# A change to a kernel

A Trainium2 kernel in raw Bass. Each change is traced through the code before it is run; then its result is given, and at the end why.

## The inputs

The reference program's inputs, by name, type and shape:

~~~text
x: float32 [12500, 64]
src: int32 [400000]
dst: int32 [400000]
edge_attr_16: float32 [400000, 16]
edge_type_16: int32 [400000]
L0_gnn_weight: float32 [16, 64, 64]
L1_gnn_W_l: float32 [64, 64]
L1_gnn_b_l: float32 [64]
L1_gnn_W_r: float32 [64, 64]
L1_gnn_W_e: float32 [16, 64]
L1_gnn_b_e: float32 [64]
~~~

## The kernel

This version passes the check below. Parts that the changes do not touch are left out, as marked.

~~~python
from contextlib import ExitStack
import concourse.bass as bass
from concourse import mybir
ALU = mybir.AluOpType
ACT = mybir.ActivationFunctionType
AX = mybir.AxisListType.X
F32 = mybir.dt.float32
I32 = mybir.dt.int32
U32 = mybir.dt.uint32
BF16 = mybir.dt.bfloat16
P = 128
G = 5
NG = 5
K = G * NG
WIN = 128
TB = 7
EPS = 1e-5
WD = 2
GRAIN = 16
WU = 4
def gnn_two_layers(nc, x, src, dst, edge_attr, edge_type, w_rel, w_l, b_l, w_r, w_e, b_e, out):
    N, D = x.shape
    E = src.shape[0]
    R = w_rel.shape[0]
    A = edge_attr.shape[1]
    S = E // (P * K)
    NT = -(-N // P)
    NN = NT * P
    FULL = N // P
    PART = N - FULL * P
    WB = P // WD
    UB = WB // WU
    HW = NT * WD
    RUNS = E // GRAIN
    MAXRUN = RUNS - P // GRAIN
    RS, RB = NG, NG - 1
# ... lines 37 to 43 stand in the diff
    M0 = D + 1 + A
    HALF = R * D // 2
    assert S * P * K == E and NB * TB == NT and NB % 2 == 0 and HALF == 512
    assert FULL == NT - 1 and S <= P and WIN == P and ROUNDS * RS == S and ROUNDS * RB == NT + 2 and D == WB
    FP, FR = 125, RUNS // 125
    HC = 5
    assert FP * FR == RUNS and FR % (2 * HC) == 0
    table0 = nc.dram_tensor("rel_table", (NN * R, D), F32, kind="Internal").ap()
    table1 = nc.dram_tensor("y_table", (NN, D), F32, kind="Internal").ap()
    runs = nc.dram_tensor("edge_runs", (RUNS, 2, P), I32, kind="Internal").ap()
    counts = [nc.dram_tensor(f"counts{h}", (NT // 2 * P, NT * P), BF16, kind="Internal").ap() for h in range(2)]
    with ExitStack() as ctx:
# ... lines 56 to 61 left out
        x_sb = sb("x_sb", [P, NT, D])
        work = sb("work", [P, 3 * NT * D // 2])
        idx, rel, last = (work[:, i * S * K:(i + 1) * S * K].rearrange("p (s k) -> p s k", k=K) for i in range(3))
        idx = idx.bitcast(I32)
        y3 = work[:, :].bitcast(BF16).rearrange("p (t c) -> p t c", t=NT)
# ... lines 67 to 84 left out
        wrel = sb("wrel", [P, R, D])
        wcomb = sb("wcomb", [P, 2, D])
        bl = sb("bl", [P, D])
# ... lines 88 to 91 left out
        cen, sqr, hb = (batch[:, i] for i in range(3))
        inv_cnt = sb("inv_cnt", [P, NT])
        bidx = sb("bidx", [WB, NT + 2], I32)
        bstage = sb("bstage", [WB, 1], I32)
        wbase = sb("wbase", [WB, 1])
        iota_h = sb("iota_h", [P, HW], BF16)
        hist = sb("hist", [WB, NT])
        tot = sb("tot", [NT, WB])
# ... lines 100 to 112 left out
        hTs = cols1
        h12, h33 = (msg_flat[:, i * TB * P:(i + 1) * TB * P].bitcast(BF16).rearrange(
# ... lines 115 to 120 left out
        hoh = oh_flat[0:FP, o:o + HC * (WB + NT)].bitcast(BF16).rearrange("p (b k c) -> p b k c", b=2, k=HC)
        bc = oh_flat[:, 2 * TB * P + HC * (WB + NT):2 * TB * P + HC * (WB + NT) + 2 * P].rearrange(
            "p (b n) -> p b n", b=2)
        cols0 = cols1
        wrel_flat = wrel[:, :, :].rearrange("p r d -> p (r d)")
        erows = wrel_flat[0:WB, 0:2 * P].bitcast(I32).rearrange("p (q e) -> p q e", q=2)
        keys = wrel_flat[0:WB, 2 * P:4 * P].rearrange("p (q e) -> p q e", q=2)
        etmp = wrel_flat[0:WB, 4 * P:7 * P].bitcast(I32).rearrange("p (q e) -> p q e", q=3)
# ... lines 129 to 132 left out
        cblk = sum1[:, 0:NT * P].bitcast(BF16).rearrange("p (b t n) -> p b t n", b=2, t=NT)
        cblk_f = sum1[:, 0:NT * P].bitcast(BF16).rearrange("p (b c) -> p b c", b=2)
        ps = ctx.enter_context(nc.psum_tensor("ps", [P, 8, 512], F32))
# ... lines 136 to 142 left out
        s_x = sem("s_x")
        s_wrel = sem("s_wrel")
# ... lines 145 to 171 left out
        s_rel1 = sem("s_rel1")
        s_out = sem("s_out")
        s_sent = [sem(f"s_sent{h}") for h in range(2)]
        def family(prefix, names):
            return {n: sem(f"{prefix}_{n}") for n in names}
        NSTEPS = 6
        NORM = ["sum", "cen", "sq", "var", "std", "rstd", "norm"]
        FA = family("table", NORM + ["hT", "relu", "first", "rest", "second", "under", "rest2", "third", "rows", "actout", "dveout"])
# ... lines 180 to 186 stand in the diff
        cstored = [sem(f"cstored{h}") for h in range(2)]
        cloaded = [sem(f"cloaded{q}") for q in range(4)]
        tstored = [sem(f"tstored{b}") for b in range(TB)]
        ystored = [sem(f"ystored{b}") for b in range(2)]
        LY = [family(f"ly{n}", ["free", "staged", "oh", "win", "acc", "attr", "attr_used"]) for n in range(2)]
        got = [[sem(f"got{n}_{g}") for g in range(NG)] for n in range(2)]
        block = ctx.enter_context(nc.Block())
        xv, outv = (v[0:FULL * P, :].rearrange("(t p) d -> p t d", p=P) for v in (x, out))
# ... lines 195 to 200 left out
        def n_from(n, least):
            return not isinstance(n, int) or n >= least
        def before_end(n, ahead):
            return not isinstance(n, int) or n + ahead < NB
        def is_dense(eng):
            return eng.value_load(flag[0:1, 0:1], min_val=0, max_val=1)
        def for_steps(eng, body, before=None, need_first=False):
            with eng.Fori(0, S) as s:
                t0 = eng.value_load(steps[0:1, bass.ds(s, 1), 0], min_val=0, max_val=MOST)
                t1 = eng.value_load(steps[0:1, bass.ds(s, 1), 1], min_val=1, max_val=MOST)
                first = None
                if need_first:
                    first = eng.value_load(steps[0:1, bass.ds(s, 1), 2], min_val=0, max_val=N - 1)
                if before:
                    before(s, t0)
                with eng.Fori(t0, t1) as t:
                    body(s, t, t0, first)
        def rounds(body):
            def run(eng):
                body(0)
                with eng.Fori(1, ROUNDS - 1) as i:
# ... lines 222 to 224 left out
        def units_of(c):
            return [(v // UB, v % UB) for v in range(RU) if v * RG // RU == c]
        def has_block(i, k):
            return not isinstance(i, int) or i * RB + k >= 2
# ... lines 229 to 233 left out
        def batches(eng, body):
            for n in range(2):
                body(n, n)
            with eng.Fori(1, NB // 2 - 1) as i:
                body(i * 2, 0)
                body(i * 2 + 1, 1)
            for n in range(NB - 2, NB):
                body(n, n % 2)
        def blocks(eng, body):
            for b in range(2):
                body(b, b)
            with eng.Fori(1, NT // 2) as i:
# ... lines 246 to 251 left out
        def tiles(v, n):
            return v[:, bass.ds(n * TB, TB), :]
        def node_cols(v, r0, r1, n):
            return v[r0:r1, bass.ds(n * TB * P, TB * P)].rearrange("r (t p) -> r t p", p=P)
        def tile_cols(b, h, c):
            return ps[:, 4 * b + 2 * h:4 * b + 2 * h + 2, :].rearrange("p q c -> p (q c)")[:, 0:TB * P].rearrange(
                "p (t c) -> p t c", c=P)[:, :, 0:c]
        def spread(v):
            return v.unsqueeze(2).broadcast_to([P, TB, D])
# ... lines 261 to 263 left out
        def gather_group(pool, ly, got, table, t, g):
            pool.wait_ge(ly["staged"], t * NG + (g + 1))
# ... lines 266 to 277 left out
        def stage_group(ly, s, t, g, eng, copy):
            eng.wait_ge(ly["free"], t * NG + (g + 1))
            copy(istage[:, g * G:g * G + G], slots(idx, s, g)).then_inc(ly["staged"], 1)
        def window_group(dve, ly, rows, s, t, g):
            dve.wait_ge(ly["free"], t * NG + (g + 1))
            if rows > D:
                if g == 0:
                    dve.wait_ge(ly["attr"], (t + 1) * 16)
                nc.vector.tensor_tensor(
                    msg[:, g * G:g * G + G, D + 1:M0], attr[:, g * G:g * G + G, :],
                    slots(last, s, g).unsqueeze(2).broadcast_to([P, G, A]), ALU.mult).then_inc(ly["attr_used"], 1)
            nc.vector.tensor_tensor(
                onehot[:, g * G:g * G + G, :], iota_w[:, :].unsqueeze(1).broadcast_to([P, G, WIN]),
                slots(rel, s, g).unsqueeze(2).broadcast_to([P, G, WIN]), ALU.is_equal).then_inc(ly["oh"], 1)
        def add_window(dve, ly, sums, rows, t, at, bank=0):
# ... lines 293 to 295 left out
            nc.vector.tensor_tensor(acc, acc, ps[0:rows, bank, 0:WIN], ALU.add).then_inc(ly["acc"], 1)
        def windows(dve, ly, sums, rows):
# ... lines 298 to 300 left out
            def step(s, t, t0, first):
# ... lines 302 to 306 left out
                nc.vector.tensor_scalar(iota_w[:, :], iota_w[:, :], float(WIN), None, ALU.add).then_inc(ly["win"], 1)
                add_window(dve, ly, sums, rows, t, nc.s_assert_within(
                    first + (t - t0) * WIN, 0, NN, skip_runtime_bounds_check_because=
                    "the windows of a superblock start at most at its last node"))
            for_steps(dve, step, before, need_first=True)
        def general_gathers(pool, ly, got, table):
            def step(s, t, t0, first):
                for g in range(NG):
                    gather_group(pool, ly, got, table, t, g)
            for_steps(pool, step)
        def general_products(pe, ly, got, rows):
            def step(s, t, t0, first):
# ... lines 319 to 321 left out
            for_steps(pe, step)
        def norm_step(dve, f, n, h, k):
            xin = tiles(x_sb, n)
            if k == 0:
                dve.nop(nofuse=True)
                nc.vector.tensor_reduce(stat[:, h, 0, :], xin, AX, ALU.add).then_inc(f["sum"], 1)
            if k == 1:
                dve.wait_ge(f["sum"], n + 1)
                if f is FB and n_from(n, 2):
                    dve.wait_ge(ystored[h], (n - h) * 8)
                nc.vector.scalar_tensor_tensor(out=cen[:, h], in0=spread(stat[:, h, 0, :]), scalar=-1.0 / D, in1=xin,
                                               op0=ALU.mult, op1=ALU.add).then_inc(f["cen"], 1)
            if k == 2:
                dve.wait_ge(f["cen"], n + 1)
                if f is FB and n_from(n, 2):
                    dve.wait_ge(f["hT"], n - 1)
                nc.vector.tensor_tensor(sqr[:, h], cen[:, h], cen[:, h], ALU.mult).then_inc(f["sq"], 1)
            if k == 3:
                dve.wait_ge(f["sq"], n + 1)
                nc.vector.tensor_reduce(stat[:, h, 1, :], sqr[:, h], AX, ALU.add).then_inc(f["var"], 1)
            if k == 4:
                dve.wait_ge(f["std"], n + 1)
                nc.vector.reciprocal(stat[:, h, 1, :], stat[:, h, 2, :]).then_inc(f["rstd"], 1)
            if k == 5:
                dve.wait_ge(f["rstd"], n + 1)
                if f is FA and n_from(n, 2):
                    dve.wait_ge(f["hT"], n - 1)
                if f is FA:
                    nc.vector.tensor_tensor(twice[:, h], cen[:, h].unsqueeze(2).broadcast_to([P, TB, 2, D]),
                                            stat[:, h, 1, :].unsqueeze(2).unsqueeze(3).broadcast_to([P, TB, 2, D]),
                                            ALU.mult).then_inc(f["norm"], 1)
                else:
                    nc.vector.tensor_tensor(hb[:, h], cen[:, h], spread(stat[:, h, 1, :]),
                                            ALU.mult).then_inc(f["norm"], 1)
        def normalise(dve, f, n, h):
            for k in range(NSTEPS):
                norm_step(dve, f, n, h, k)
        def deviation(act, f, n, h):
            act.wait_ge(f["var"], n + 1)
            nc.scalar.activation(stat[:, h, 2, :], stat[:, h, 1, :], ACT.Sqrt, bias=eps[:, 0:1],
                                 scale=1.0 / D).then_inc(f["std"], 1)
        @block.gpsimd
        def _(pool):
# ... lines 365 to 376 left out
            for b in range(TB):
                pool.wait_ge(tstored[b], 16 * NB)
            nc.gpsimd.memset(msg[:, :, CNT:CNT + 1], 1.0).then_inc(s_ones, 1)
            dense = is_dense(pool)
            def gather_runs(b):
                pool.wait_ge(FK["staged"], b + 1)
                pool.nop(nofuse=True)
                pool.indirect_dma_start(
                    erows.rearrange("p q e -> p (q e)"), None, runs.rearrange("r q e -> r (q e)"),
                    bass.IndirectOffsetOnAxis(ap=bstage[:, 0:1].bitcast(U32), axis=0)).then_inc(got_runs, 16)
            with pool.If(dense > 0):
                def gather_round(i):
                    for c in range(RG):
# ... lines 390 to 393 left out
                        for k, u in units_of(c):
                            if u == GATHER_AT and has_block(i, k + 1):
                                gather_runs(i * RB + k)
# ... lines 397 to 400 left out
            with pool.If(dense > 0):
                pool.nop(nofuse=True)
            with pool.Else():
                for b in range(2):
                    pool.wait_ge(ystored[b], 8 * NB)
                pool.wait_ge(s_rel1, 1)
                general_gathers(pool, LY[1], got[1], table1)
        @block.sync
# ... lines 409 to 419 stand in the diff
            sp.dma_start(wcomb[D + 1:M0, 0], w_e).then_inc(s_w, 16)
            sp.dma_start(bl[:, :], b_l.rearrange("(a d) -> a d", a=1).broadcast_to([P, D])).then_inc(s_w, 16)
            def store_rows(n, h):
                for t in range(TB):
                    sp.wait_ge(FA["actout"], n * TB + (t + 1))
                    sp.wait_ge(FA["dveout"], n * TB + (t + 1))
                    sp.dma_start(t0v[:, bass.ds(n * TB + t, 1), :].rearrange("p t c -> p (t c)"),
                                 tbuf[:, t].rearrange("p h c -> p (h c)")).then_inc(tstored[t], 16)
            batches(sp, store_rows)
            def load_attr(s, t, t0=None, first=None):
                sp.wait_ge(LY[0]["attr_used"], t * NG + 1)
                sp.dma_start(attr[:, :, :].rearrange("p k a -> p (k a)"),
                             attrv[bass.ds(s, 1)].rearrange("s p c -> (s p) c")).then_inc(LY[0]["attr"], 16)
            sp.wait_ge(s_plan, 1)
# ... lines 434 to 441 stand in the diff
                with sp.Fori(0, S) as s:
# ... lines 443 to 450 stand in the diff
                sp.wait_ge(FB["y"], n + 1)
                sp.dma_start(tiles(t1v, n), cen[:, h]).then_inc(ystored[h], 16)
# ... lines 453 to 459 stand in the diff
                sp.wait_ge(FB["ylow"], NB)
                sp.wait_ge(s_end, 1)
                sp.dma_start(idx, edges(src)).then_inc(s_src1, 16)
                sp.wait_ge(FB["cols"], NB)
                sp.dma_start(dst_i, edges(dst)).then_inc(s_dst1, 16)
        @block.scalar
        def _(act):
            act.dma_start(dst_i, edges(dst)).then_inc(s_dst, 16)
            act.wait_ge(s_nfill, 1)
            act.dma_start(nxt[:, 0:S - 1], dst[K:K + (S - 1) * P * K].rearrange("(s p k) -> p s k", p=P, k=K)[:, :, 0:1]
                          .rearrange("p s k -> p (s k)"), allow_slow_non_contiguous=True).then_inc(s_nxt, 16)
            act.dma_start(nxt[0:P - 1, S - 1:S], dst[K + (S - 1) * P * K:E].rearrange("(p k) -> p k", k=K)[:, 0:1],
# ... lines 472 to 477 stand in the diff
                act.dma_start(runs[MAXRUN:MAXRUN + 1, q, :], v[E - P:E].rearrange("(r e) -> r e", r=1)).then_inc(s_runs, 16)
            act.wait_ge(s_fill, 7)
            def table_batch(n, h):
                act.wait_ge(FA["hT"], n + 1)
                nc.scalar.activation(hTs[:, h], tile_cols(0, h, P), ACT.Relu).then_inc(FA["relu"], 1)
                act.wait_ge(FA["relu"], n + 1)
                if n_from(n, 2):
                    act.wait_ge(FA["rows"], (n - 1) * TB)
                nc.scalar.copy(h12[:, h], hTs[:, h]).then_inc(FA["first"], 1)
                take_rows(n - 1, 1 - h, n, h)
            def take_rows(m, q, n, h):
                for t in range(TB):
                    if n_from(m, 0):
                        act.wait_ge(FA["rows"], m * TB + (t + 1))
                        if n_from(m, 1):
                            act.wait_ge(tstored[t], m * 16)
                        nc.scalar.copy(tbuf[:, t, 0], ps[:, 4 + 2 * ((q + t) % 2), :]).then_inc(FA["actout"], 1)
                    if t == 3 and before_end(n, 1):
                        deviation(act, FA, n + 1, 1 - h)
            deviation(act, FA, 0, 0)
            batches(act, table_batch)
            take_rows(NB - 1, 1, NB, 0)
            act.wait_ge(s_plan, 1)
            dense = is_dense(act)
            def write_unit(b, h, u):
                if u == 0 and n_from(b, 2):
                    act.wait_ge(cstored[h], (b - h) * 8)
                act.wait_ge(FU["done"], b * UB + (u + 1))
                nc.scalar.copy(
                    cblk[:, h, :, u * WU * WD:(u + 1) * WU * WD].rearrange("p t (w d) -> p w t d", d=WD),
                    unit_cols(u).rearrange("p w (t d) -> p w t d", d=WD)).then_inc(FU["out"], 1)
                if u == UB - 1:
                    act.wait_ge(FU["out"], b * UB + UB)
                    act.dma_start(counts_of(b, h), cblk_f[:, h]).then_inc(cstored[h], 16)
            def write_round(i):
                for c in range(RG):
# ... lines 514 to 517 left out
                    for k, u in units_of(c):
                        if has_block(i, k):
                            write_unit(i * RB + k - 2, k % 2, u)
            with act.If(dense > 0):
                for b in range(TB):
                    act.wait_ge(tstored[b], 16 * NB)
# ... lines 524 to 529 left out
            def take_cols(n, h):
                if n_from(n, 2):
                    act.wait_ge(FB["base"], n - 1)
                nc.scalar.copy(cols0[0:M0, h], node_cols(sum0, 0, M0, n)).then_inc(FB["cols"], 1)
            def put_back(n, h):
                act.wait_ge(FB["hT"], n + 1)
                nc.scalar.activation(cols0[CNT:CNT + 1, h], cols0[CNT:CNT + 1, h], ACT.Sign).then_inc(FB["sign"], 1)
                nc.scalar.copy(cols0[0:D, h], tile_cols(1, h, P)[0:D]).then_inc(FB["back"], 1)
            def take_y(n, h):
                act.wait_ge(FB["base"], n + 1)
                nc.scalar.copy(cen[:, h], tile_cols(0, h, P)[:, :, D:2 * D]).then_inc(FB["y"], 1)
                nc.scalar.copy(y3[:, bass.ds(n * TB, TB), 0:D], tile_cols(0, h, P)[:, :, D:2 * D]).then_inc(FB["yhi"], 1)
            def mid_batch(n, h):
                if n_from(n, 1):
                    put_back(n - 1, 1 - h)
                deviation(act, FB, n, h)
                if not isinstance(n, int) or n < NB - 1:
                    take_cols(n + 1, 1 - h)
                if n_from(n, 1):
                    take_y(n - 1, 1 - h)
                act.wait_ge(FB["norm"], n + 1)
                nc.scalar.activation(sqr[:, h], hb[:, h], ACT.Relu).then_inc(FB["h"], 1)
            take_cols(0, 0)
            batches(act, mid_batch)
            put_back(NB - 1, 1)
# ... lines 555 to 565 stand in the diff
                act.wait_ge(s_sent[1], 16)
            act.dma_start(out[FULL * P:N, :], x_sb[0:PART, FULL]).then_inc(s_out, 16)
            act.wait_ge(s_out, 16)
            dense = is_dense(act)
            with act.If(dense > 0):
                act.wait_ge(s_sent[0], 16 * (NT // 2))
                act.nop(nofuse=True)
            with act.Else():
                act.nop(nofuse=True)
        @block.tensor
        def _(pe):
            def hist_step(c, q, first=False, end=False):
                pe.wait_ge(s_hoh, c + 1)
                for k in range(HC):
                    mm = pe.matmul(ps[0:WB, 7, 0:NT], hoh[:, q, k, 0:WB], hoh[:, q, k, WB:WB + NT],
                                   start=(k == 0 and first), stop=(k == HC - 1 and end))
                mm.then_inc(s_hmm, 1)
            HS = FR // HC
            hist_step(0, 0, first=True)
            hist_step(1, 1)
            with pe.Fori(1, HS // 2 - 1) as i:
# ... lines 587 to 591 left out
            pe.matmul(ps[0:NT, 6, 0:WB], hist[:, :], ones[0:WB, 0:WB], start=True, stop=True).then_inc(s_tot, 1)
            pe.wait_ge(s_totc, 1)
            pe.matmul(ps[0:WB, 5, 0:NT], upper[0:WB, 0:WB], hist[:, :], start=True, stop=False)
            pe.matmul(ps[0:WB, 5, 0:NT], tot[:, :], upper[0:NT, 0:NT], start=False, stop=True).then_inc(s_begin, 1)
# ... lines 596 to 608 left out
            def rel_rows(n, h):
                pe.wait_ge(FA["third"], n + 1)
                for t in range(TB):
                    if n_from(n, 1) or t >= 2:
                        pe.wait_ge(FA["actout"], n * TB + (t - 1))
                        pe.wait_ge(FA["dveout"], n * TB + (t - 1))
                    for q in range(2):
                        bank, half = ps[:, 4 + 2 * ((h + t) % 2) + q, :], slice(q * HALF, (q + 1) * HALF)
                        for r in range(3):
                            pe.matmul(bank, h12[:, h, t, :], wpart[:, r, half], start=(r == 0), stop=False)
                        pe.matmul(bank, h33[:, h, t, :], wpart[:, 3, half], start=False, stop=False)
                        mm = pe.matmul(bank, h33[0:D, h, t, :], wpart[0:D, 2, half], start=False, stop=True)
                    mm.then_inc(FA["rows"], 1)
            def table_batch(n, h):
                pe.wait_ge(FA["norm"], n + 1)
                if n_from(n, 2):
                    pe.wait_ge(FA["relu"], n - 1)
                pe.nop(nofuse=True)
                for t in range(TB):
                    mm = pe.transpose(tile_cols(0, h, P)[:, t, :], twice[:, h, t].rearrange("p q d -> p (q d)"),
                                      ident[:, :])
                mm.then_inc(FA["hT"], 1)
                if n_from(n, 1):
                    rel_rows(n - 1, 1 - h)
            batches(pe, table_batch)
            rel_rows(NB - 1, 1)
            dense = is_dense(pe)
            def count_unit(b, u):
                pe.wait_ge(FU["onehots"], b * UB + (u + 1))
                if n_from(b, 1) or u >= 2:
                    pe.wait_ge(FU["out"], b * UB + (u - 1))
                for w in range(WU):
                    mm = pe.matmul(unit_cols(u)[:, w, :], oh_lo[:, u % 4, w, :], oh_hi[:, u % 4, w, :],
                                   start=True, stop=True)
                mm.then_inc(FU["done"], 1)
            with pe.If(dense > 0):
                def product_round(i):
# ... lines 646 to 652 stand in the diff
                                             ident[0:WB, 0:WB]).then_inc(FK["turned"], 1)
                            if has_block(i, k):
                                count_unit(i * RB + k - 2, u)
                        s = i * RS + c // NG
                        if c % NG == 0 and n_from(s, 2):
                            pe.wait_ge(LY[0]["acc"], s)
                        product_group(pe, LY[0], got[0], M0, s, c % NG, BANKS[c // NG])
                rounds(product_round)(pe)
            with pe.Else():
                general_products(pe, LY[0], got[0], M0)
            def turn_h(n, h):
                pe.wait_ge(FB["h"], n + 1)
                if n_from(n, 2):
                    pe.wait_ge(FB["back"], n - 1)
                pe.nop(nofuse=True)
                for t in range(TB):
                    mm = pe.transpose(tile_cols(1, h, P)[0:D, t, :], sqr[:, h, t, :], ident[:, :])
# ... lines 670 to 672 left out
                for t in range(TB):
                    mm = pe.matmul(tile_cols(0, h, P)[:, t, :], cols0[0:M0, h, t, :],
                                   wcomb[0:M0].rearrange("f q d -> f (q d)"), start=True, stop=True)
                mm.then_inc(FB["base"], 1)
            def mid_batch(n, h):
                pe.wait_ge(FB["cols"], n + 1)
                if n_from(n, 2):
                    pe.wait_ge(FB["xbase"], n - 1)
                    pe.wait_ge(FB["yhi"], n - 1)
                for t in range(TB):
                    mm = pe.transpose(tile_cols(0, h, M0)[:, t, :], cols0[0:M0, h, t, :], ident[0:M0, 0:M0])
                mm.then_inc(FB["sumT"], 1)
                if n_from(n, 1):
                    turn_h(n - 1, 1 - h)
# ... lines 687 to 703 stand in the diff
                def turn_sums(n, h):
                    pe.wait_ge(FC["cols1"], n + 1)
                    pe.nop(nofuse=True)
                    for t in range(TB):
                        mm = pe.transpose(tile_cols(1, h, P)[:, t, 0:D], cols1[0:D, h, t, :], ident[0:D, 0:D])
                    mm.then_inc(FC["turned"], 1)
                batches(pe, turn_sums)
        @block.vector
        def _(dve):
            chain = [0]
            def link(ins):
                chain[0] += 1
                ins.then_inc(s_v, 1)
                dve.wait_ge(s_v, chain[0])
            nc.vector.memset(x_sb[:, FULL, :], 0.0).then_inc(s_xfill, 1)
# ... lines 719 to 725 left out
            link(nc.vector.tensor_scalar(wbase[:, :], icol[0:WB, :], float(WD), None, ALU.mult))
            dve.wait_ge(s_dstf, 16)
            link(nc.vector.tensor_scalar(fcol_i[:, 0, :], dst_f[:, :, 0], WD.bit_length() - 1, WB - 1,
                                         ALU.arith_shift_right, ALU.bitwise_and))
            link(nc.vector.tensor_single_scalar(fcol_i[:, 1, :], dst_f[:, :, 0], P.bit_length() - 1,
                                                ALU.arith_shift_right))
            link(nc.vector.tensor_copy(fcol, fcol_i))
            def hist_onehots(c, q):
                if n_from(c, 2):
                    dve.wait_ge(s_hmm, c - 1)
                for r, lo, hi in ((0, 0, WB), (1, WB, WB + NT)):
                    ins = nc.vector.tensor_tensor(
                        hoh[:, q, :, lo:hi], iota[0:FP, 0:hi - lo].unsqueeze(1).broadcast_to([FP, HC, hi - lo]),
                        fcol[:, r, bass.ds(c * HC, HC)].unsqueeze(2).broadcast_to([FP, HC, hi - lo]), ALU.is_equal)
                ins.then_inc(s_hoh, 1)
            hist_onehots(0, 0)
            hist_onehots(1, 1)
            with dve.Fori(1, FR // HC // 2) as i:
# ... lines 744 to 746 left out
            nc.vector.tensor_copy(hist[:, :], ps[0:WB, 7, 0:NT]).then_inc(s_hist, 1)
            dve.wait_ge(s_hist, 1)
            link(nc.vector.tensor_reduce(col[0:WB, 3:4], hist[:, :], AX, ALU.max))
            link(nc.vector.tensor_scalar(bad[0:WB, 0:1], col[0:WB, 3:4], float(P // GRAIN - 1), None, ALU.is_gt))
            dve.wait_ge(s_tot, 1)
            nc.vector.tensor_copy(tot[:, :], ps[0:NT, 6, 0:WB]).then_inc(s_totc, 1)
            dve.wait_ge(s_begin, 1)
            link(nc.vector.tensor_scalar(hist[:, :], ps[0:WB, 5, 0:NT], -1.0, 0.0, ALU.add, ALU.max))
            link(nc.vector.tensor_scalar(bidx[:, 0:NT], hist[:, :], float(MAXRUN), None, ALU.min))
# ... lines 756 to 764 left out
            link(nc.vector.scalar_tensor_tensor(out=idx, in0=idx, scalar=float(R), in1=typ_i,
                                                op0=ALU.mult, op1=ALU.add))
# ... lines 767 to 769 left out
            link(nc.vector.tensor_tensor(coli[0:S, 0:1], col[0:S, 1:2], col[0:S, 0:1], ALU.subtract))
            link(nc.vector.tensor_single_scalar(coli[0:S, 1:2], coli[0:S, 0:1], WIN.bit_length() - 1,
                                                ALU.arith_shift_right))
            link(nc.vector.tensor_scalar(col[0:S, 2:3], coli[0:S, 1:2], 1.0, None, ALU.add))
            link(nc.vector.tensor_scalar(bad[0:S, 2:3], col[0:S, 2:3], 1.0, None, ALU.is_gt))
            dve.sem_inc(s_bad, 1)
            nc.vector.tensor_scalar(bc[0:S, 0, :], ones[0:S, :], col[0:S, 0:1], None, ALU.mult).then_inc(s_bc, 1)
            nc.vector.tensor_scalar(bc[0:S, 1, :], ones[0:S, :], col[0:S, 2:3], None, ALU.mult).then_inc(s_bc, 1)
# ... lines 778 to 782 left out
            link(nc.vector.tensor_tensor(rel, dst_i, first_b[:, :].unsqueeze(2).broadcast_to([P, S, K]),
                                         ALU.subtract))
            dve.wait_ge(s_badsum, 1)
            link(nc.vector.tensor_reduce(col[0:1, 4:5], ps[0:1, 6, 0:4], AX, ALU.add))
# ... lines 787 to 794 left out
            dve.wait_ge(s_wrel, 32)
            for r in range(3):
                link(nc.vector.tensor_copy(wpart[:, r, :], wrel_flat))
                if r < 2:
                    link(nc.vector.tensor_tensor(wrel_flat, wrel_flat, wpart[:, r, :], ALU.subtract))
# ... lines 800 to 802 left out
            dve.wait_ge(s_x, 32)
            def take_rows(m, q, n, h):
                k = 0
                for t in range(TB):
                    if before_end(n, 1) and t != 4:
                        norm_step(dve, FA, n + 1, 1 - h, k)
                        k += 1
                    if n_from(m, 0):
                        dve.wait_ge(FA["rows"], m * TB + (t + 1))
                        if n_from(m, 1):
# ... lines 813 to 831 stand in the diff
            take_rows(NB - 1, 1, NB, 0)
# ... lines 833 to 856 stand in the diff
                dve.wait_ge(FK["turned"], b + 1)
                nc.vector.tensor_copy(kcol, ps[:, 6, 0:2 * WB].rearrange("p (q w) -> p q w", q=2)).then_inc(s_kcol, 1)
                dve.wait_ge(s_kcol, b + 1)
            def unit_onehots(b, u):
                if n_from(b, 1) or u >= 4:
                    dve.wait_ge(FU["done"], b * UB + (u - 3))
                for w in range(WU):
                    c = u * WU + w
                    nc.vector.tensor_scalar(oh_lo[:, u % 4, w, :], iota_h[:, 0:P], kcol[:, 1, c:c + 1], None,
                                            ALU.is_equal)
                    ins = nc.vector.tensor_scalar(oh_hi[:, u % 4, w, :], iota_h[:, :], kcol[:, 0, c:c + 1], None,
                                                  ALU.is_equal)
                ins.then_inc(FU["onehots"], 1)
            with dve.If(dense > 0):
                def add_first(s, bank):
                    first = dve.value_load(steps[0:1, bass.ds(s, 1), 2], min_val=0, max_val=N - 1)
                    add_window(dve, LY[0], sum0, M0, s, first, bank)
                def onehot_round(i):
                    for c in range(RG):
                        if c % NG == 1 and n_from(i, 1) or c > NG:
                            if c % NG == 1:
                                add_first(i * RS + c // NG - 1, BANKS[(c // NG - 1) % RS])
                        nxt_group = ahead(i, c)
                        if nxt_group:
                            s, g = nxt_group
                            window_group(dve, LY[0], M0, s, s, g)
# ... lines 883 to 890 stand in the diff
                dve.wait_ge(s_ones, 1)
                for g in range(AHEAD):
                    window_group(dve, LY[0], M0, 0, 0, g)
                rounds(onehot_round)(dve)
                add_first(S - 1, BANKS[RS - 1])
                dve.wait_ge(FU["done"], NT * UB)
                dve.wait_ge(LY[0]["acc"], S + 1)
                dve.sem_inc(s_end, 1)
            with dve.Else():
                for b in range(TB):
                    dve.wait_ge(tstored[b], 16 * NB)
                nc.vector.memset(sum1[:, :], 0.0).then_inc(LY[1]["acc"], 1)
                windows(dve, LY[0], sum0, M0)
# ... lines 904 to 921 stand in the diff
                nc.vector.tensor_tensor(tiles(x_sb, n), tiles(x_sb, n), sums[:, :, 0:D], ALU.add).then_inc(FB["x1"], 1)
                nc.vector.tensor_scalar(inv_cnt[:, bass.ds(n * TB, TB)], sums[:, :, CNT], 1.0, None,
                                        ALU.max).then_inc(FB["cnt"], 1)
# ... lines 925 to 947 stand in the diff
            with dve.If(dense > 0):
                blocks(dve, dense_block)
            with dve.Else():
                dve.wait_ge(s_dst1, 16)
                nc.vector.tensor_tensor(rel, dst_i, first_b[:, :].unsqueeze(2).broadcast_to([P, S, K]),
                                        ALU.subtract).then_inc(s_rel1, 1)
                dve.wait_ge(s_rel1, 1)
                dve.wait_ge(s_src1, 16)
# ... lines 956 to 960 left out
                def results(n, h):
                    dve.wait_ge(FC["turned"], n + 1)
                    nc.vector.tensor_tensor(sqr[:, h], tile_cols(1, h, D), spread(inv_cnt[:, bass.ds(n * TB, TB)]),
                                            ALU.mult).then_inc(FC["mean"], 1)
                    dve.wait_ge(FC["mean"], n + 1)
                    nc.vector.tensor_tensor(tiles(x_sb, n), tiles(x_sb, n), sqr[:, h], ALU.add).then_inc(FC["res"], 1)
                def final_batch(n, h):
                    nc.vector.tensor_copy(cols1[0:D, h], node_cols(sum1, 0, D, n)).then_inc(FC["cols1"], 1)
                    if n_from(n, 1):
                        results(n - 1, 1 - h)
                batches(dve, final_batch)
                results(NB - 1, 1)
# ... lines 973 to 988 left out
~~~

## The check

Each version is built for the chip and then run in the instruction-level simulator with its race detector on. The run must end, and the outputs must be finite and agree with the reference within bounds. A version can fail by a data race, a semaphore race, a deadlock, NaN or inf, wrong values, a read of memory that it has not written, or a refusal by the build. The simulator fills memory that was never written with NaN and refuses most reads of bytes that still belong to an earlier tile.

## Change 1, to the kernel above

~~~diff
--- before.py
+++ after.py
@@ -37,7 +37,7 @@
     ROUNDS = S // RS
     RG, RU = RS * NG, RB * UB
     AHEAD = 3
-    KEYS_AT, TURN_AT, GATHER_AT = 9, 12, 14
+    KEYS_AT, TURN_AT, GATHER_AT = 6, 12, 14
     BANKS = (0, 1, 0, 1, 7)
     NB = NT // TB
     CNT = D
@@ -180,7 +180,7 @@
         FB = family("mid", NORM + ["cols", "sumT", "x1", "cnt", "inv", "h", "hT", "back", "sign", "bias", "base",
                                    "y", "yhi", "xbase", "res1", "ymid", "ylow"])
         FC = family("fin", ["cols1", "turned", "mean", "res"])
-        FK = family("keys", ["staged", "own", "made", "turned"])
+        FK = family("keys", ["staged", "own", "turned"])
         FU = family("unit", ["onehots", "done", "out"])
         FD = family("dense", ["half", "parts", "res"])
         got_runs = sem("got_runs")
@@ -409,11 +409,11 @@
         def _(sp):
             sp.dma_start(dst_f, dst.rearrange("(p c g) -> p c g", p=FP, g=GRAIN)).then_inc(s_dstf, 16)
             sp.dma_start(x_sb[:, 0:FULL], xv).then_inc(s_x, 16)
+            for q in range(2):
+                sp.dma_start(wrel[q * D:(q + 1) * D], w_rel.rearrange("r f o -> f r o")).then_inc(s_wrel, 16)
             sp.wait_ge(s_xfill, 1)
             sp.dma_start(x_sb[0:PART, FULL], x[FULL * P:N, :]).then_inc(s_x, 16)
             sp.wait_ge(s_wfill, 1)
-            for q in range(2):
-                sp.dma_start(wrel[q * D:(q + 1) * D], w_rel.rearrange("r f o -> f r o")).then_inc(s_wrel, 16)
             sp.dma_start(wcomb[0:D, 1], w_l).then_inc(s_w, 16)
             sp.dma_start(wcomb[0:D, 0], w_r).then_inc(s_w, 16)
             sp.dma_start(wcomb[D:D + 1, 0], b_e.rearrange("(a d) -> a d", a=1)).then_inc(s_w, 16)
@@ -434,8 +434,7 @@
             dense = is_dense(sp)
             def load_counts(b, h):
                 for q in range(2):
-                    if n_from(b, 2):
-                        sp.wait_ge(FD["half"], b * 2 + (q - 3))
+                    sp.wait_ge(FD["half"], b * 2 + (q + 1))
                     cut = slice(q * NT * P // 2, (q + 1) * NT * P // 2)
                     sp.dma_start(cblk_f[:, h, cut], counts_of(b, h)[:, cut]).then_inc(cloaded[2 * h + q], 16)
             with sp.If(dense > 0):
@@ -443,8 +442,6 @@
                     load_attr(s, s)
                 for h in range(2):
                     sp.wait_ge(cstored[h], 8 * NT)
-                for h in range(2):
-                    load_counts(h, h)
             with sp.Else():
                 for_steps(sp, load_attr)
             def store_y(n, h):
@@ -453,7 +450,7 @@
             batches(sp, store_y)
             dense = is_dense(sp)
             with sp.If(dense > 0):
-                with sp.Fori(1, NT // 2) as i:
+                with sp.Fori(0, NT // 2 - 1) as i:
                     for h in range(2):
                         load_counts(i * 2 + h, h)
             with sp.Else():
@@ -472,6 +469,8 @@
                           allow_slow_non_contiguous=True).then_inc(s_nxt, 16)
             act.dma_start(idx, edges(src)).then_inc(s_idx, 16)
             act.dma_start(typ_i, edges(edge_type)).then_inc(s_typ, 16)
+            act.wait_ge(s_x, 32)
+            act.wait_ge(s_wrel, 32)
             for q, v in enumerate((src, dst)):
                 over = bass.AP(v.tensor, v.offset, [[GRAIN, MAXRUN], [1, P]])
                 act.dma_start(runs[0:MAXRUN, q, :], over).then_inc(s_runs, 16)
@@ -555,11 +554,11 @@
             take_y(NB - 1, 1)
             dense = is_dense(act)
             with act.If(dense > 0):
+                act.wait_ge(FD["res"], 1)
+                act.dma_start(outv[:, FULL - 1, :], x_sb[:, FULL - 1, :]).then_inc(s_sent[0], 16)
                 with act.Fori(0, NT // 2 - 1) as i:
-                    act.wait_ge(FD["res"], i * 2 + 2)
+                    act.wait_ge(FD["res"], i * 2 + 4)
                     act.dma_start(outv[:, bass.ds(i * 2, 2), :], x_sb[:, bass.ds(i * 2, 2), :]).then_inc(s_sent[0], 16)
-                act.wait_ge(FD["res"], NT)
-                act.dma_start(outv[:, FULL - 1, :], x_sb[:, FULL - 1, :]).then_inc(s_sent[0], 16)
             with act.Else():
                 act.wait_ge(FC["res"], NB)
                 act.dma_start(outv, x_sb[:, 0:FULL, :]).then_inc(s_sent[1], 16)
@@ -646,7 +645,7 @@
                     for c in range(RG):
                         for k, u in units_of(c):
                             if u == TURN_AT and has_block(i, k + 1):
-                                pe.wait_ge(FK["made"], i * RB + k)
+                                pe.wait_ge(FK["own"], (i * RB + k) * 8)
                                 pe.nop(nofuse=True)
                                 pe.transpose(ps[:, 6, 0:WB], keys[:, 0, :], ident[0:WB, 0:WB])
                                 pe.transpose(ps[:, 6, WB:2 * WB], keys[:, 1, :],
@@ -687,17 +686,19 @@
             batches(pe, mid_batch)
             turn_h(NB - 1, 1)
             dense = is_dense(pe)
-            def dense_block(b, h):
-                if n_from(b, 2):
-                    pe.wait_ge(FD["parts"], b - 1)
+            def dense_block(n, h):
+                if n_from(n, 2):
+                    pe.wait_ge(FD["parts"], n - 1)
                 for q in range(2):
-                    pe.wait_ge(cloaded[2 * h + q], (b - h) * 8 + 16)
+                    if n_from(n, 2):
+                        pe.wait_ge(cloaded[2 * h + q], (n - h) * 8)
                     for t in range(q * NT // 2, (q + 1) * NT // 2):
                         mm = pe.matmul(ps[:, h, 0:3 * D], cblk[:, h, t, :], y3[:, t, :],
                                        start=(t == 0), stop=(t == NT - 1))
                     mm.then_inc(FD["half"], 1)
             with pe.If(dense > 0):
                 pe.wait_ge(FB["ylow"], NB)
+                pe.wait_ge(FU["out"], NT * UB)
                 blocks(pe, dense_block)
             with pe.Else():
                 general_products(pe, LY[1], got[1], D)
@@ -813,19 +814,25 @@
                             dve.wait_ge(tstored[t], m * 16)
                         nc.vector.tensor_copy(tbuf[:, t, 1],
                                               ps[:, 5 + 2 * ((q + t) % 2), :]).then_inc(FA["dveout"], 1)
-            def split_h(n, h):
-                dve.wait_ge(FA["first"], n + 1)
-                nc.vector.tensor_tensor(hTs[:, h], hTs[:, h], h12[:, h], ALU.subtract).then_inc(FA["rest"], 1)
-                dve.wait_ge(FA["rest"], n + 1)
-                nc.vector.tensor_copy(h33[:, h], hTs[:, h]).then_inc(FA["second"], 1)
-                dve.wait_ge(FA["second"], n + 1)
-                nc.vector.tensor_copy(h12[D:P, h], h33[D:P, h]).then_inc(FA["under"], 1)
-                nc.vector.tensor_tensor(hTs[:, h], hTs[:, h], h33[:, h], ALU.subtract).then_inc(FA["rest2"], 1)
-                dve.wait_ge(FA["under"], n + 1)
-                dve.wait_ge(FA["rest2"], n + 1)
-                nc.vector.tensor_copy(h33[:, h], hTs[:, h]).then_inc(FA["third"], 1)
+                    if before_end(n, 0) and t < 5:
+                        split_step(n, h, t)
+            def split_step(n, h, k):
+                if k == 0:
+                    dve.wait_ge(FA["first"], n + 1)
+                    nc.vector.tensor_tensor(hTs[:, h], hTs[:, h], h12[:, h], ALU.subtract).then_inc(FA["rest"], 1)
+                if k == 1:
+                    dve.wait_ge(FA["rest"], n + 1)
+                    nc.vector.tensor_copy(h33[:, h], hTs[:, h]).then_inc(FA["second"], 1)
+                if k == 2:
+                    dve.wait_ge(FA["second"], n + 1)
+                    nc.vector.tensor_copy(h12[D:P, h], h33[D:P, h]).then_inc(FA["under"], 1)
+                if k == 3:
+                    nc.vector.tensor_tensor(hTs[:, h], hTs[:, h], h33[:, h], ALU.subtract).then_inc(FA["rest2"], 1)
+                if k == 4:
+                    dve.wait_ge(FA["under"], n + 1)
+                    dve.wait_ge(FA["rest2"], n + 1)
+                    nc.vector.tensor_copy(h33[:, h], hTs[:, h]).then_inc(FA["third"], 1)
             def table_batch(n, h):
-                split_h(n, h)
                 take_rows(n - 1, 1 - h, n, h)
             normalise(dve, FA, 0, 0)
             batches(dve, table_batch)
@@ -833,24 +840,33 @@
             dense = is_dense(dve)
             def stage_runs(b):
                 nc.vector.tensor_copy(bstage[:, :], bidx[:, bass.ds(b, 1)]).then_inc(FK["staged"], 1)
-            def make_keys(b):
-                own = [0]
-                def chained(ins):
-                    own[0] += 1
-                    ins.then_inc(FK["own"], 1)
-                    dve.wait_ge(FK["own"], b * 7 + own[0])
-                dve.wait_ge(got_runs, (b + 1) * 16)
-                chained(nc.vector.tensor_scalar(etmp[:, 0], erows[:, 1], wbase[:, 0:1], None, ALU.subtract))
-                chained(nc.vector.tensor_single_scalar(etmp[:, 1], etmp[:, 0], WD.bit_length() - 1, ALU.arith_shift_right))
-                chained(nc.vector.tensor_scalar(etmp[:, 2], erows[:, 0], P.bit_length() - 1, WD.bit_length() - 1,
-                                                ALU.arith_shift_right, ALU.arith_shift_left))
-                chained(nc.vector.tensor_tensor(keys[:, 0], etmp[:, 0], etmp[:, 2], ALU.add))
-                chained(nc.vector.tensor_single_scalar(etmp[:, 0], erows[:, 0], P - 1, ALU.bitwise_and))
-                chained(nc.vector.tensor_copy(keys[:, 1], etmp[:, 0]))
-                nc.vector.scalar_tensor_tensor(out=keys[:, 0], in0=etmp[:, 1], scalar=512.0, in1=keys[:, 0],
-                                               op0=ALU.mult, op1=ALU.add).then_inc(FK["made"], 1)
-                chained(nc.vector.tensor_scalar(wbase[:, :], wbase[:, :], float(P), None, ALU.add))
-                stage_runs(b + 1)
+            def make_keys(b, k):
+                if k == 0:
+                    dve.wait_ge(got_runs, (b + 1) * 16)
+                else:
+                    dve.wait_ge(FK["own"], b * 8 + k)
+                if k == 0:
+                    ins = nc.vector.tensor_scalar(etmp[:, 0], erows[:, 1], wbase[:, 0:1], None, ALU.subtract)
+                if k == 1:
+                    ins = nc.vector.tensor_single_scalar(etmp[:, 1], etmp[:, 0], WD.bit_length() - 1,
+                                                         ALU.arith_shift_right)
+                if k == 2:
+                    ins = nc.vector.tensor_scalar(etmp[:, 2], erows[:, 0], P.bit_length() - 1, WD.bit_length() - 1,
+                                                  ALU.arith_shift_right, ALU.arith_shift_left)
+                if k == 3:
+                    ins = nc.vector.tensor_tensor(keys[:, 0], etmp[:, 0], etmp[:, 2], ALU.add)
+                if k == 4:
+                    ins = nc.vector.tensor_single_scalar(etmp[:, 0], erows[:, 0], P - 1, ALU.bitwise_and)
+                if k == 5:
+                    ins = nc.vector.tensor_copy(keys[:, 1], etmp[:, 0])
+                if k == 6:
+                    ins = nc.vector.tensor_scalar(wbase[:, :], wbase[:, :], float(P), None, ALU.add)
+                if k == 7:
+                    ins = nc.vector.scalar_tensor_tensor(out=keys[:, 0], in0=etmp[:, 1], scalar=512.0, in1=keys[:, 0],
+                                                         op0=ALU.mult, op1=ALU.add)
+                ins.then_inc(FK["own"], 1)
+                if k == 7:
+                    stage_runs(b + 1)
             def take_keys(b):
                 if n_from(b, 1):
                     dve.wait_ge(FU["onehots"], b * UB)
@@ -883,8 +899,9 @@
                         for k, u in units_of(c):
                             if has_block(i, k):
                                 unit_onehots(i * RB + k - 2, u)
-                            if u == KEYS_AT and has_block(i, k + 1):
-                                make_keys(i * RB + k - 1)
+                            if KEYS_AT <= u < KEYS_AT + 4 and has_block(i, k + 1):
+                                for step in range(2 * (u - KEYS_AT), 2 * (u - KEYS_AT) + 2):
+                                    make_keys(i * RB + k - 1, step)
                             if u == UB - 1 and has_block(i, k + 1):
                                 take_keys(i * RB + k - 1)
                 stage_runs(0)
@@ -904,18 +921,22 @@
                 n_steps = dve.value_load(steps[0:1, S - 1:S, 1], min_val=1, max_val=MOST)
                 dve.wait_ge(LY[0]["acc"], n_steps + 1)
                 dve.sem_inc(s_end, 1)
-            def split_y(n, h):
+            def split_y(n, h, k):
                 part = y3[:, bass.ds(n * TB, TB), :]
-                dve.wait_ge(FB["y"], n + 1)
-                dve.wait_ge(FB["yhi"], n + 1)
-                nc.vector.tensor_tensor(tiles(x_sb, n), tiles(x_sb, n), tile_cols(0, h, P)[:, :, 0:D],
-                                        ALU.add).then_inc(FB["xbase"], 1)
-                nc.vector.tensor_tensor(hb[:, h], cen[:, h], part[:, :, 0:D], ALU.subtract).then_inc(FB["res1"], 1)
-                dve.wait_ge(FB["res1"], n + 1)
-                nc.vector.tensor_copy(part[:, :, D:2 * D], hb[:, h]).then_inc(FB["ymid"], 1)
-                dve.wait_ge(FB["ymid"], n + 1)
-                nc.vector.tensor_tensor(part[:, :, 2 * D:3 * D], hb[:, h], part[:, :, D:2 * D],
-                                        ALU.subtract).then_inc(FB["ylow"], 1)
+                if k == 0:
+                    dve.wait_ge(FB["y"], n + 1)
+                    dve.wait_ge(FB["yhi"], n + 1)
+                    nc.vector.tensor_tensor(tiles(x_sb, n), tiles(x_sb, n), tile_cols(0, h, P)[:, :, 0:D],
+                                            ALU.add).then_inc(FB["xbase"], 1)
+                if k == 1:
+                    nc.vector.tensor_tensor(hb[:, h], cen[:, h], part[:, :, 0:D], ALU.subtract).then_inc(FB["res1"], 1)
+                if k == 2:
+                    dve.wait_ge(FB["res1"], n + 1)
+                    nc.vector.tensor_copy(part[:, :, D:2 * D], hb[:, h]).then_inc(FB["ymid"], 1)
+                if k == 3:
+                    dve.wait_ge(FB["ymid"], n + 1)
+                    nc.vector.tensor_tensor(part[:, :, 2 * D:3 * D], hb[:, h], part[:, :, D:2 * D],
+                                            ALU.subtract).then_inc(FB["ylow"], 1)
             def mid_batch(n, h):
                 dve.wait_ge(FB["sumT"], n + 1)
                 sums = tile_cols(0, h, M0)
@@ -925,23 +946,27 @@
                 dve.wait_ge(FB["x1"], n + 1)
                 if n_from(n, 2):
                     dve.wait_ge(FB["h"], n - 1)
-                normalise(dve, FB, n, h)
-                nc.vector.tensor_tensor(tiles(x_sb, n), tiles(x_sb, n),
-                                        bl[:, :].unsqueeze(1).broadcast_to([P, TB, D]), ALU.add).then_inc(FB["bias"], 1)
-                if n_from(n, 1):
-                    split_y(n - 1, 1 - h)
+                for k in range(NSTEPS):
+                    norm_step(dve, FB, n, h, k)
+                    if n_from(n, 1) and 2 <= k:
+                        split_y(n - 1, 1 - h, k - 2)
+                    if k == 3:
+                        nc.vector.tensor_tensor(tiles(x_sb, n), tiles(x_sb, n), bl[:, :].unsqueeze(1).broadcast_to(
+                            [P, TB, D]), ALU.add).then_inc(FB["bias"], 1)
             batches(dve, mid_batch)
-            split_y(NB - 1, 1)
+            for k in range(4):
+                split_y(NB - 1, 1, k)
             dve.wait_ge(FB["cnt"], NB)
             nc.vector.reciprocal(inv_cnt[:, :], inv_cnt[:, :]).then_inc(FB["inv"], 1)
             dve.wait_ge(FB["inv"], 1)
             dve.wait_ge(FB["xbase"], NB)
             dense = is_dense(dve)
-            def dense_block(b, h):
-                dve.wait_ge(FD["half"], b * 2 + 2)
+            def dense_block(n, h):
+                b = n - 2 if n_from(n, 2) else NT - 2 + n
+                dve.wait_ge(FD["half"], n * 2 + 2)
                 nc.vector.tensor_reduce(sqr[:, h, 0, :], ps[:, h, 0:3 * D].rearrange("p (q d) -> p d q", q=3), AX,
                                         ALU.add).then_inc(FD["parts"], 1)
-                dve.wait_ge(FD["parts"], b + 1)
+                dve.wait_ge(FD["parts"], n + 1)
                 xt = x_sb[:, bass.ds(b, 1), :].rearrange("p t d -> p (t d)")
                 nc.vector.scalar_tensor_tensor(out=xt, in0=sqr[:, h, 0, :], scalar=inv_cnt[:, bass.ds(b, 1)], in1=xt,
                                                op0=ALU.mult, op1=ALU.add).then_inc(FD["res"], 1)
~~~

### Trace

1. The hunks, in order.
 - Constants: `KEYS_AT` 9 to 6.
 - `FK` loses "made".
 - SP: the `wrel` loads move ahead of the `s_xfill` and `s_wfill` waits.
 - SP `load_counts`: always waits on `FD["half"]`; the two preloads go; the late loop runs `Fori(0, NT // 2 - 1)`. Touches `cblk`, `cloaded`.
 - ACT: waits `s_x` 32 and `s_wrel` 32 before the `runs` copies.
 - ACT output: tile FULL-1 is sent first, later thresholds shifted by two.
 - PE: the key transpose waits on `FK["own"]`; `dense_block` uses resident `cblk` for n = 0, 1 (banks 0, 1) and waits `FU["out"]`.
 - DVE table phase: `split_h` becomes `split_step` inside `take_rows` (`hTs`, `h12`, `h33`).
 - DVE keys: `make_keys` takes a step, 8 steps over 4 units (`etmp`, `keys`, `wbase`).
 - DVE mid phase: `split_y` gets steps between the norm steps (`x_sb`, `hb`, `y3`, `cen`).
 - DVE `dense_block`: tile b = n - 2, or NT - 2 + n at first.

2. Sizes. WB = 128/2 = 64, UB = 64/4 = 16, D = 64, RB = 4, RS = 5, RU = 64, RG = 25. NT = 98 fits the asserts (NB = 14, ROUNDS = 25, S = 125).

3. Loads and ACT waits. `wrel` halves cover partitions 0 to 127, so the DMAs write all of it; the first DVE touch printed follows `dve.wait_ge(s_wrel, 32)`. What `s_wfill` covers is in omitted lines, though `wcomb` still loads after it. The added ACT waits need `s_xfill`, which DVE's first printed instruction raises, and SP needs nothing from ACT to issue these loads. No cycle here.

4. Keys. Can step k overtake its input? `dve.wait_ge(FK["own"], b * 8 + k)` makes every earlier step complete; step 0 waits `got_runs`. For block 0, step 3 writes `keys[:, 0]` after `own >= 3`, step 4 rewrites `etmp[:, 0]` after `own >= 4`, step 7 reads `keys[:, 0]` and `etmp[:, 1]` after 7. PE's `(i * RB + k) * 8` is 8 for block 0 and 8(b+1) in general, so all eight steps are done. The steps sit at u = 6..9, the transpose at 12.
 Does `stage_runs(b + 1)` release `erows` too early? Step 7 reads no `erows`, and steps 0 to 6 are complete by its wait. The previous transpose has read `keys` because `take_keys` waits `FK["turned"]`. Closed.

5. Table phase. Batch n, `take_rows(n - 1, 1 - h, n, h)`: at t = 0 norm step 0 of batch n+1, the row copy, then `split_step(n, h, 0)` waiting `FA["first"] >= n + 1`. ACT raises `first` before its own `take_rows`, from `hT` and rows of batch n-2, so that wait is met. Step 4 at t = 4 raises `third`; PE wants it only in `rel_rows(n)`, issued after the transposes of batch n+1.
 At t = 3, norm step 3 raises `var` before the DVE row wait; ACT's `deviation` comes after its own t = 3 copy; DVE waits `std` only at t = 5. PE's rows t = 3 need `actout` and `dveout` of two rows earlier. Every wait looks backward. Norm steps 1 to 5 still follow `first`, hence `hT`, so any PE read of `twice` for batch n is over before `cen` or `sqr` is written. For n = NB, `before_end(n, 0)` is false. Closed.

6. Dense product. n = 0 and 1 read `cblk` halves written by ACT for blocks NT-2 (h = 0) and NT-1 (h = 1); `pe.wait_ge(FU["out"], NT * UB)` covers all 98 * 16 copies. SP load b waits `half >= 2b + q + 1`, exactly PE's half (n = b, q), and its earlier `cstored[h]` wait of 8*NT means the stores have read `cblk`. PE n = 2, h = 0 waits `cloaded` 16, the first load; n = 97, h = 1 waits 768 = 48 loads of 16, and the loop issues 48. DVE: n = 0 gives tile 96, n = 1 tile 97, n = 2 tile 0, n = 97 tile 95. ACT sends tile 96 after res 1, tiles 0 and 1 after res 4, tiles 94 and 95 after res 98; 1 + 48 = 49 sends match `16 * (NT // 2)`. Closed.

7. Mid phase, data. Split step 1 reads `cen[:, 1 - h]`, step 2 waits `res1`, step 3 waits `ymid`. The bias add at k = 3 and `xbase` both update `x_sb`, but on tiles of n and n-1. So the operands are disjoint. The remaining question is whether the new position of the `FB["y"]` wait can be met.

8. DVE order in `mid_batch(n)` now: norm step 2; then, for n >= 1, `split_y(n - 1, 1 - h, 0)`, whose first line is `dve.wait_ge(FB["y"], n + 1)` with its own n being n - 1, thus y >= n; only afterwards norm step 3, `nc.vector.tensor_reduce(stat[:, h, 1, :], sqr[:, h], AX, ALU.add).then_inc(f["var"], 1)`.
 ACT order in `mid_batch(n)`, untouched by the diff: `put_back(n - 1, 1 - h)`, then `deviation(act, FB, n, h)`, which begins `act.wait_ge(f["var"], n + 1)`, then `take_cols`, and only then `take_y(n - 1, 1 - h)`, which increments `FB["y"]`.

9. First trips by hand. n = 0: no split; DVE raises var to 1, ACT passes `deviation(0)`, DVE finishes the norm, ACT runs its Relu. `FB["y"]` is 0, since ACT calls `take_y` only for n >= 1.
 n = 1: DVE runs norm steps 0, 1 and 2, then waits `FB["y"] >= 1`, with var still 1. ACT performs `put_back(0, 0)`, then waits var >= 2. The only increment that would make var 2 is DVE norm step 3 of n = 1, behind DVE's wait. The only increment making y 1 is ACT `take_y(0, 0)`, behind ACT's wait.

10. Can another engine break it? PE raises `base` and `hT` but neither `var` nor `y`; SP only waits on `FB["y"]`. The Trainium skill's architecture page says each engine has its own instruction stream, synchronised only through semaphores, and its tensor engine page calls the ACT and DVE queues strict FIFO, so neither later instruction can go around its wait. The old code ran all six norm steps before `split_y`, so `var` came first. The cycle is independent of timing and of the `dense` flag.

11. Weighing. Keys, table phase and dense product close on their printed waits. The mid phase has a two-engine cycle at batch 1, met before the dense product and on every schedule. The forecast is a hang with DVE waiting on `FB["y"]` and ACT on `FB["var"]`.

Verdict before the run: it deadlocks (chance of passing: 2 in 100).

### Result

The version deadlocked.

~~~text
DeadlockException: Deadlock detected!
simulate(): machine quiescent with 10 timeline(s) still parked — deadlock:
  Core 0: ACT waits for DVE, DVE waits for ACT.
  The program has branches, so an instruction said to be still to come may never run.
  Core 0: ACT is stuck at I-3379 (Activation, kernel.py:361): mid_var (Sem159) is 1 and must be >= 2. DVE I-10502 (TensorReduce, kernel.py:341) would add 1, but comes 2 instructions after I-10499, where DVE is stuck; 4 more instructions would add to it.
  Core 0: DVE is stuck at I-10499 (EventSemaphore, just before kernel.py:929): mid_y (Sem174) is 0 and must be >= 1. ACT I-3383 (TensorCopy, kernel.py:539) would add 1, but comes 2 instructions after I-3379, where ACT is stuck; 5 more instructions would add to it.
  Core 0: PL is stuck at I-11090 (EventSemaphore): barrier_Pool_Activation_PE_DVE_SP_gather (Sem96) is 0 and must be >= 4. ACT I-11081 (Drain) would add 1, but comes 70 instructions after I-3379, where ACT is stuck; 3 more instructions would add to it.
  Core 0: PE is stuck at I-6168 (RegisterAlu, just before kernel.py:682): mid_cols (Sem163) is 2 and must be >= 3. ACT I-
~~~

## Trying a fix

Steps 8 and 9 of the trace found this fault at batch 1. ACT at I-3379 holds mid_var at 1, short of 2; DVE at I-10499 holds mid_y at 0, short of 1. The split must start after norm step 3; its fourth part then follows the loop.

~~~diff
--- before.py
+++ after.py
@@ -949,9 +949,11 @@
                 for k in range(NSTEPS):
                     norm_step(dve, FB, n, h, k)
-                    if n_from(n, 1) and 2 <= k:
-                        split_y(n - 1, 1 - h, k - 2)
+                    if n_from(n, 1) and 3 <= k:
+                        split_y(n - 1, 1 - h, k - 3)
                     if k == 3:
                         nc.vector.tensor_tensor(tiles(x_sb, n), tiles(x_sb, n), bl[:, :].unsqueeze(1).broadcast_to(
                             [P, TB, D]), ALU.add).then_inc(FB["bias"], 1)
+                if n_from(n, 1):
+                    split_y(n - 1, 1 - h, 3)
             batches(dve, mid_batch)
             for k in range(4):
~~~

Norm step 3 now raises var to n + 1 before the wait for y >= n, so ACT passes deviation(n) and reaches take_y(n - 1). All four split parts still run once per batch, on the other half. The left-out waits of turn_h likely concern batch n - 1 only. The dense product was not reached before; its counts close, so a hidden second fault is the main risk. Chance of passing: 88 in 100.

The patched version passed the check.

The pass confirms that the cycle is gone; the patched version was not run on a chip. It cures the fault, but the fourth split part no longer follows a norm step of its own. "The split must start after norm step 3" is too strong: running `take_y` before `deviation` on ACT would likely also do. The forecast guessed at `turn_h`'s left-out waits.

## Why change 1 failed

A wait cannot be met by an increment queued behind another wait that itself needs an increment queued behind the first. This rests on the code's order and on the Trainium skill's statement that the ACT and DVE queues are strict FIFO. By that rule a chip would hang too; not run.

The earlier code ran all of `normalise` before `split_y`, so `var` always came first.

The trace in hindsight. The forecast was right, and by the real cause. Steps 8 and 9 decided it, and the message shows the state that they derived. Its mid_cols at 2 agrees with `take_cols(1, 1)` having run before the stall.

Recounted: NT = 98 gives 48 loads for each `cloaded` semaphore, a last wait of 768 and 49 sends.

Step 3 left the extent of `s_wfill` to omitted lines. The patched version, which differs only in the `split_y` placement, passes with the key, table, dense and load hunks in place. That supports steps 3 to 6 for the paths the check ran, without testing any hunk alone.

To carry over. When a semaphore wait is moved earlier in an engine's stream, list what the producing engine must itself wait for before it raises that semaphore, following the chain through any other engine. Check that each increment on that list which must come from the waiting engine is still issued ahead of the moved wait.
